# A change to a kernel

A Trainium2 kernel in raw Bass. Each change is traced through the code before it is run; then its result is given, and at the end why.

## The inputs

From the reference program:

~~~python
kernel_name = 'mk_prb_d2_jaxref_r8_2f1d19'
~~~

The reference program's inputs, by name, type and shape:

~~~text
L0_attn_x: float32 [8, 512, 128]
L0_attn_Wq: float32 [128, 128]
L0_attn_bq: float32 [128]
L0_attn_Wk: float32 [2, 128, 128]
L0_attn_bk: float32 [2, 128]
L0_attn_Wv: float32 [2, 128, 128]
L0_attn_bv: float32 [2, 128]
L0_attn_Wo: float32 [128, 128]
L0_attn_bo: float32 [128]
L0_attn_ln_g: float32 [128]
L0_attn_ln_b: float32 [128]
L0_ffn_router_w: float32 [8, 128]
L0_ffn_router_b: float32 [8]
L0_ffn_expert_w: float32 [8, 128, 128]
L0_ffn_expert_b: float32 [8, 128]
L1_attn_wq: float32 [128, 128]
L1_attn_wk: float32 [128, 128]
L1_attn_wv: float32 [128, 128]
L1_attn_wgq: float32 [128, 64]
L1_attn_wgk: float32 [128, 64]
L1_attn_wgv: float32 [128, 64]
L1_attn_r_out_w: float32 [64, 128]
L1_attn_gate_local_w: float32 [16, 8]
L1_attn_gate_remote_w: float32 [16, 8]
L1_attn_w_out: float32 [128, 128]
L1_ffn_gate_w: float32 [8, 128]
L1_ffn_w1: float32 [8, 128, 512]
L1_ffn_b1: float32 [8, 512]
L1_ffn_w2: float32 [8, 512, 128]
L1_ffn_b2: float32 [8, 128]
~~~

## The kernel

This version passes the check below. Parts that the changes do not touch are left out, as marked.

~~~python
from contextlib import ExitStack
import concourse.bass as bass
from concourse import mybir
F32 = mybir.dt.float32
BF16 = mybir.dt.bfloat16
I32 = mybir.dt.int32
ALU = mybir.AluOpType
ACT = mybir.ActivationFunctionType
AX = mybir.AxisListType.X
P = 128
EPS = 1e-5
NEG = -1e30
# ... lines 13 to 15 left out
        self.eng, self.sem, self.n = eng, sem, 0
# ... lines 17 to 28 left out
def build(nc, d, out, sorted0, sorted1, ydram):
    B, S, C = d["L0_attn_x"].shape
# ... lines 31 to 34 left out
    H, LH, HD, W, NL = 16, 8, 8, 32, 64
    T = S // P
    NT = B * T
# ... lines 38 to 42 left out
    NB = S // W
# ... lines 44 to 51 left out
    with ctx:
        def sb(name, shape, dt=F32):
            return ctx.enter_context(nc.sbuf_tensor(name, shape, dt))
        def sem(name):
            return ctx.enter_context(nc.semaphore(name))
        x_all = sb("x_all", [P, NT, C])
        xr_all = sb("xr_all", [P, NT, ROW])
        xnT_all = sb("xnT_all", [C, B * (W + S)])
# ... lines 60 to 74 left out
        eye32 = sb("eye32", [P, W], BF16)
        negs = sb("negs", [P, G * W], BF16)
        later = sb("later", [P, W])
        m_prev = sb("m_prev", [P, G, W])
        m_cur = sb("m_cur", [P, G, W])
# ... lines 80 to 138 left out
        def view(n, parts=P, dt=F32):
            a = arena[0:parts, at[0]:at[0] + n]
            at[0] += n
            assert at[0] <= limit[0], at[0]
            return a if dt == F32 else a.bitcast(dt)
        psum = ctx.enter_context(nc.psum_tensor("psum", [P, 8, 512], F32))
# ... lines 145 to 169 left out
        s_slot = sem("s_slot")
# ... lines 171 to 175 left out
        def alone(eng):
            eng.sem_inc(s_alone, 1)
# ... lines 178 to 180 left out
        def xnT(b, lo=0, hi=S):
            return xnT_all[:, b * (W + S) + W + lo:b * (W + S) + W + hi]
# ... lines 183 to 194 left out
        def x_loads(sp):
            for b in range(B):
                sp.dma_start(x_all[:, b * T:(b + 1) * T, :], x_v[:, b * T:(b + 1) * T, :]).then_inc(s_x[b], 16)
# ... lines 198 to 238 left out
        def setup_pool(g):
# ... lines 240 to 244 left out
            ch.after(g.memset(xnT_all[:, :].rearrange("p (b n) -> p b n", b=B)[:, :, 0:W], 0.0))
            ch.after(g.memset(pre_row, 0.0))
            ch.after(g.memset(block1[:, :], 1.0))
            ch.after(g.memset(bmask[:, :, :], float(S) ** -2))
# ... lines 249 to 278 left out
            for g4 in range(G):
                q = slice(W * g4, W * g4 + W)
                keep(eye32[:, :], [[-1, W]], -W * g4, 1, 1.0, ALU.not_equal)
                keep(later[q, :], [[1, W]], -1, -1)
                keep(m_prev[q, :, :], [[0, G], [-1, W]], -1, 1)
                keep(m_cur[q, :, :], [[0, G], [1, W]], 0, -1)
# ... lines 285 to 318 left out
        def setup_act(act):
            act.wait_ge(s_w, 16 * N_W)
            act.wait_ge(s_tr, 1)
            act.activation(rwT[:, :, :].rearrange("p a e -> p (a e)"), psum[:, 4, 2 * C:2 * C + 2 * E],
                           ACT.Copy).then_inc(s_seta, 1)
            act.activation(woT[:, :], psum[:, 4, C:2 * C], ACT.Copy).then_inc(s_seta, 1)
            act.activation(wog[:, :], psum[:, 4, C:2 * C], ACT.Copy, scale=lng[:, 0:1]).then_inc(s_seta, 1)
            act.activation(b1T[:, :], psum[:, 4, 3 * C:3 * C + E * FC], ACT.Copy).then_inc(s_seta, 1)
            act.wait_ge(s_tr, 2)
            act.activation(weT, psum[:, 5:7, :].rearrange("p a (b c) -> p (a b) c", c=C), ACT.Copy).then_inc(s_seta, 1)
# ... lines 329 to 365 left out
        def layer1_dve(v):
# ... lines 367 to 372 left out
            ch.after(v.tensor_scalar(wgk[:, 0:LAT], wgk[:, 0:LAT], NL / S, None, ALU.mult))
            ch.after(v.tensor_scalar(wgv[:, :], wgv[:, :], NL / S, None, ALU.mult))
# ... lines 375 to 381 left out
        def batch(bt):
            return bt[0] + bt[1] * 2
# ... lines 384 to 399 left out
        def norm_dve(v, layer):
            def statistics(i):
                ch = Chain(v, s_chain)
                tiles = [i * 2 * T + t for t in range(2 * T)]
                if layer:
                    for t, n in enumerate(tiles):
                        if t % T == 0:
                            v.wait_ge(s_yl[t // T], 16 * (i + 1))
                        xt = flat(x_all, n)
# ... lines 409 to 413 left out
                for t, n in enumerate(tiles):
                    if not layer and t % T == 0:
                        v.wait_ge(s_x[n // T], 16)
                    ch.after(v.bn_stats(flat(st_all, n), flat(x_all, n)))
# ... lines 418 to 427 left out
            def rows(i):
# ... lines 429 to 431 left out
                alone(v)
                ch.link(v.reciprocal(rs, rs))
                ch.link(v.scalar_tensor_tensor(out=m, in0=m, scalar=-0.5, in1=rs, op0=ALU.mult, op1=ALU.mult))
                for b in (2 * i, 2 * i + 1):
                    for t in range(T):
                        n = b * T + t
                        ins = v.tensor_scalar(xr_all[:, n, 0:C], flat(x_all, n), rstd[:, n:n + 1], mean[:, n:n + 1],
# ... lines 439 to 457 left out
        def norm_pe(pe, layer):
            def stage(pe, prev, cur):
                if cur:
                    b = batch(cur)
# ... lines 462 to 469 left out
                if prev:
                    b = batch(prev)
# ... lines 472 to 477 left out
        def norm_act(act, layer):
# ... lines 479 to 482 left out
            def channels(i):
                for b in (2 * i, 2 * i + 1):
                    act.wait_ge(s_tp, B * layer + b + 1)
                    act.activation(xnT(b), psum[:, b % 2, :], ACT.Copy).then_inc(s_xT, 1)
# ... lines 487 to 496 left out
        def routing_dve(v, layer):
# ... lines 498 to 556 left out
            ch.link(v.tensor_scalar(dst2[:, :], dst2[:, :], float(P), None, ALU.mult))
            ch.link(v.tensor_tensor(rd[:, :, :], rd[:, :, :], dst2[:, :].unsqueeze(1).to_broadcast([P, NT, E]),
                                    ALU.add))
            for c, m in ((0, m1), (1, m2))[:layer + 1]:
                ch.link(v.tensor_tensor(rc[:, :, :], rd[:, :, :], m[:, :, :], ALU.mult))
                ch.link(v.tensor_reduce(slotf[:, :], rc[:, :, :], AX, ALU.add))
                ch.link(v.tensor_copy(slot[:, c, :], slotf[:, :]))
            c4 = cmp_[:, 0:nt * E].rearrange("p (k e) -> p k e", e=E)
            ch.link(v.tensor_tensor(c4, kidx[:, 0:nt].unsqueeze(2).to_broadcast([P, nt, E]),
                                    src2[:, :].unsqueeze(1).to_broadcast([P, nt, E]), ALU.is_ge))
            ch.link(v.tensor_reduce(kexp[:, 0:nt], c4, AX, ALU.add))
            ch.link(v.tensor_scalar(expert[:, layer, 0:nt], kexp[:, 0:nt], float(E - 1), None, ALU.min))
            ch.restart()
            v.engine_nop().then_inc(s_slot, 1)
        def routing_act(act, layer):
            act.wait_ge(s_rt, 3 * layer + 1)
            act.activation(ex[:, :, :], ra[:, :, :], ACT.Exp).then_inc(s_rex, 1)
        def routing_pe(pe, layer):
            pe.wait_ge(s_rt, 3 * layer + 2)
            m = mb[:, :, :].rearrange("p t e -> p (t e)")
            pe.matmul(psum[:, 6, 0:NT * E], lower[:, :], m, start=True, stop=True)
            pe.matmul(psum[:, 7, 0:NT * E], onesb[:, 0:P], m, start=True, stop=True).then_inc(s_rps, 1)
        def scatter_pool(g, layer, choice, dst):
            g.wait_ge(s_slot, layer + 1)
            g.wait_ge(s_xn, B * (layer + 1))
            g.wait_ge(s_pre[layer], 16)
            if layer and not choice:
                g.tensor_copy(xr_all[:, :, C:C + 1], gate[:, 0, :].unsqueeze(2)).then_inc(s_ids, 1)
                g.wait_ge(s_ids, 1)
            for t in range(NT):
                if layer:
                    g.wait_ge(c_sxr, (choice * NT + t) // 6 + 1)
                elif t < 2 * B:
                    g.wait_ge(a_zqr, 2 + t // 2)
                g.indirect_dma_start(out=dst, out_offset=bass.IndirectOffsetOnAxis(ap=slot[:, choice, t:t + 1], axis=0),
                                     in_=xr_all[:, t, :], in_offset=None, bounds_check=dst.shape[0] - 1,
                                     oob_is_err=False).then_inc(s_sc, 16)
        NKN = T * NK * H
        NQN = T * H
        NN = NKN + NQN
        NG = C + 1
        limit[0] = SPACE + E * F
        start_views()
        a_uk = view(B * 2 * S)
        a_zqs = view(B * S)
        a_nn = view(B * NN)
        both = at[0]
        a_uq = [view(S) for _ in range(2)]
        a_tk = [view(2 * S) for _ in range(2)]
        a_sq = [view(S) for _ in range(2)]
        a_k2 = view(2 * S)
        assert at[0] - both <= 6600
        start_views(both)
        a_kh = [view(2 * S).rearrange("p (t k c) -> p t k c", t=T, k=NK) for _ in range(2)]
        a_G = view(2 * NG).rearrange("p (k c) -> p k c", k=NK)
        a_GT = view(2 * C).rearrange("p (k c) -> p k c", k=NK)
        a_s = view(2 * C).rearrange("p (k c) -> p k c", k=NK)
# ... lines 614 to 626 stand in the diff
        limit[0] = SPACE
        small = [cmp_[:, k:k + n] for k, n in ((0, NKN), (NKN, NQN), (NKN + NQN, NQN), (NKN + 2 * NQN, T),
                                               (NKN + 2 * NQN + T, T), (NKN + 2 * NQN + 2 * T, T))]
        a_kn, a_rq, a_ve, a_rl, a_nb = small[0], small[1:3], small[3], small[4], small[5]
        (a_q, a_tqr, a_uqr, a_zqr, a_sqr, a_nsq, a_nsu, a_k, a_tkr, a_ukr, a_k2r, a_red, a_root, b_all) = (
# ... lines 632 to 666 stand in the diff
            for j in range(4):
# ... lines 668 to 679 stand in the diff
            if n is not None and n > 0:
                group_pe_products(pe, n - 1)
            if n is not None and n < NGR:
                group_pe_transposes(pe, n)
        def group_act(act, n):
            if n is not None and n < NGR:
                act.wait_ge(g_xTp, n + 1)
                act.activation(g_xT, psum[:, 1, :], ACT.Copy).then_inc(g_xTr, 1)
        def group_scattered(eng, n):
            if n >= 0:
                eng.wait_ge(g_sc[n % GID], (n // GID + 1) * 64)
        def group_numbers(v, n):
            r = n % 2
            v.wait_ge(g_ld[r], (n // 2 + 1) * 16)
            group_scattered(v, n - GID)
            v.tensor_copy(g_id[n % GID].unsqueeze(2), g_x[r][:, :, C + 1:C + 2].bitcast(I32)).then_inc(g_idr, 1)
        def group_results(v, n):
            v.wait_ge(g_yp, n + 1)
            group_scattered(v, n - GY)
            v.tensor_tensor(g_y[n % GY], psum[:, 3, :].rearrange("p (j c) -> p j c", j=4), g_w[n % 2][:, :, 1, :],
                            ALU.add).then_inc(g_yr, 1)
        def group_dve(v, n):
            if n is not None and n > 0:
                group_results(v, n - 1)
            if n is not None and n < NGR:
                group_numbers(v, n)
        def group_pool(g, n):
            if n is None or n == 0:
                return
            n -= 1
            g.wait_ge(g_idr, n + 1)
            g.wait_ge(g_yr, n + 2)
            for j in range(4):
                g.indirect_dma_start(out=ydram, out_offset=bass.IndirectOffsetOnAxis(
                    ap=g_id[n % GID][:, j:j + 1], axis=0), in_=g_y[n % GY][:, j, :], in_offset=None,
                    bounds_check=ydram.shape[0] - 1, oob_is_err=False).then_inc(g_sc[n % GID], 16)
        def feat_pe(pe, prev, cur):
            if cur:
                b, r = batch(cur), cur[0] % 2
                pe.wait_ge(a_uqr, b + 1)
                pe.matmul(psum[:, r, :], b3[:, 0:C], onesb[:, :], start=True, stop=False)
                pe.matmul(psum[:, r, :], wqT[:, :], xnT(b), start=False, stop=True).then_inc(a_q, 1)
                pe.wait_ge(a_ukr, b + 1)
                for t in range(T):
                    o = psum[:, 2 + 2 * r + t // 2, (t % 2) * 2 * C:(t % 2 + 1) * 2 * C]
                    pe.matmul(o, onesb[:, 0:P], b3[:, C:3 * C], start=True, stop=False)
                    mm = pe.matmul(o, xnT(b, t * P, (t + 1) * P), wkT[:, :], start=False, stop=True)
                mm.then_inc(a_k, 1)
            if prev:
                b, r = batch(prev), prev[0] % 2
                pe.wait_ge(a_sqr, b + 1)
                pe.wait_ge(a_nsu, b + 1)
                for t in range(T):
                    mm = pe.matmul(psum[:, 6 + r, t * H:(t + 1) * H], a_sq[r][:, t * P:(t + 1) * P],
                                   block1[:, :], start=True, stop=True)
                mm.then_inc(a_nsq, 1)
        def keys_psum(r):
            return psum[:, 2 + 2 * r:4 + 2 * r, :].rearrange("p a c -> p (a c)")
        def feat_tanh(act, cur):
            b, r = batch(cur), cur[0] % 2
            act.wait_ge(a_q, b + 1)
            act.wait_ge(a_zqr, b + 1)
            act.activation(a_uq[r], psum[:, r, :], ACT.Tanh, scale=0.5).then_inc(a_tqr, 1)
            act.wait_ge(a_k, b + 1)
            act.wait_ge(a_ukr, b + 1)
            act.activation(a_tk[r], keys_psum(r), ACT.Tanh, scale=0.5).then_inc(a_tkr, 1)
        def feat_act(act, prev, cur):
            if cur and prev:
                feat_tanh(act, cur)
            if prev:
                b = batch(prev)
                act.wait_ge(a_ukr, b + 3)
                act.wait_ge(a_red, b + 1)
                act.activation(a_k2, a_uk[:, bass.ds(b * 2 * S, 2 * S)], ACT.Square, bias=1.0).then_inc(a_k2r, 1)
            if cur:
                b, r = batch(cur), cur[0] % 2
                act.wait_ge(a_uqr, b + 3)
                act.wait_ge(a_nsq, b)
                act.activation(a_sq[r], a_uq[r], ACT.Square, bias=1.0).then_inc(a_sqr, 1)
        def feat_dve(v, prev, cur):
            if cur:
                b, r = batch(cur), cur[0] % 2
# ... lines 762 to 765 left out
                v.tensor_scalar(a_zqs[:, bass.ds(b * S, S)], a_uq[r], 1.0, None, ALU.add).then_inc(a_zqr, 1)
                v.wait_ge(a_tkr, b + 1)
                v.scalar_tensor_tensor(out=a_uk[:, bass.ds(b * 2 * S, 2 * S)], in0=a_tk[r], scalar=1.0,
                                       in1=keys_psum(r), op0=ALU.add, op1=ALU.mult).then_inc(a_ukr, 1)
            if prev:
                b, r = batch(prev), prev[0] % 2
                v.wait_ge(a_k2r, b + 1)
                v.tensor_reduce(a_nn[:, bass.ds(b * NN, NKN)], a_k2.rearrange("p (n e) -> p n e", e=HD), AX,
                                ALU.add).then_inc(a_red, 1)
                v.wait_ge(a_nsq, b + 2)
                v.tensor_copy(a_nn[:, bass.ds(b * NN + NKN, NQN)], psum[:, 6 + r, 0:NQN]).then_inc(a_nsu, 1)
        def roots_act(act):
            act.wait_ge(a_red, 1 + B)
            act.wait_ge(a_nsu, 2 + B)
            act.activation(a_nn[:, 0:NN], a_nn[:, 0:NN], ACT.Sqrt).then_inc(a_root, 1)
            act.activation(a_nn[:, NN:B * NN], a_nn[:, NN:B * NN], ACT.Sqrt).then_inc(a_rest, 1)
        def roots_dve(v):
            v.wait_ge(a_root, 1)
            v.tensor_scalar(a_nn[:, 0:NN], a_nn[:, 0:NN], 2e-6, None, ALU.add).then_inc(a_root, 1)
            v.wait_ge(a_root, 2)
            v.wait_ge(a_zqr, 2 + B)
            v.wait_ge(a_sqr, B)
            v.sem_inc(b_all, 1)
        def rest_dve(v):
            v.wait_ge(a_rest, 1)
            v.tensor_scalar(a_nn[:, NN:B * NN], a_nn[:, NN:B * NN], 2e-6, None, ALU.add).then_inc(a_rest, 1)
            v.wait_ge(a_rest, 2)
        def state_pe(pe, three, two, one, mid, behind):
            if two:
                b, r = batch(two), two[0] % 2
                pe.wait_ge(b_gs, b + 1)
                for k in range(NK):
                    mm = pe.transpose(psum[:, 2, k * C:(k + 1) * C], a_G[:, k, 0:C], ident[:, :])
                mm.then_inc(b_gt, 1)
                pe.wait_ge(b_gts, b + 1)
                for k in range(NK):
                    mm = pe.matmul(psum[:, 2, 2 * C + k * C:2 * C + (k + 1) * C], a_GT[:, k, :], wvT[:, k, :],
                                   start=True, stop=True)
                mm.then_inc(b_st, 1)
            if mid is not None and mid > 0:
                group_pe_products(pe, mid - 1)
            if three:
                b = batch(three)
                pe.wait_ge(b_on, b + 1)
                for t in range(T):
                    mm = pe.transpose(psum[:, 6, t * P:(t + 1) * P], a_on[:, t, :], ident[:, :])
                mm.then_inc(b_oTp, 1)
            if two:
                b, r = batch(two), two[0] % 2
                pe.wait_ge(b_bd, b + 1)
                alone(pe)
                for t in range(T):
                    mm = pe.matmul(psum[:, 4, t * C:(t + 1) * C], a_zqs[:, b * S + t * P:b * S + (t + 1) * P],
                                   a_bd, start=True, stop=True)
                mm.then_inc(b_out, 1)
            if mid is not None and mid < NGR:
                group_pe_transposes(pe, mid)
# ... lines 823 to 829 stand in the diff
                    mm = pe.matmul(psum[:, 7, t * C:(t + 1) * C], a_oT[:, t * P:(t + 1) * P], wog[:, :],
                                   start=False, stop=(t == T - 1), skip_group_check=True)
                mm.then_inc(b_wo, 1)
            if one:
                b, r = batch(one), one[0] % 2
                pe.wait_ge(b_kh, b + 1)
                for k in range(NK):
                    for t in range(T):
                        mm = pe.matmul(psum[:, 0, k * NG:(k + 1) * NG], a_kh[r][:, t, k, :],
                                       xr_all[:, bass.ds(b * T + t, 1), 0:NG].rearrange("p a c -> p (a c)"),
                                       start=(t == 0), stop=(t == T - 1))
                mm.then_inc(b_g, 1)
            group_pe_step(pe, behind)
        def state_act(act, three, two, one, mid, behind):
            if two:
                b, r = batch(two), two[0] % 2
                act.wait_ge(b_gt, b + 1)
                act.activation(a_GT.rearrange("p k c -> p (k c)"), psum[:, 2, 0:2 * C],
                               ACT.Copy).then_inc(b_gts, 1)
            if three:
                b, r = batch(three), three[0] % 2
                act.wait_ge(b_rl, b + 1)
                for t in range(T):
                    ins = act.activation(a_on[:, t, :], a_o[r][:, t, :], ACT.Identity, bias=a_nb[:, t:t + 1],
                                         scale=a_rl[:, t:t + 1])
                ins.then_inc(b_on, 1)
# ... lines 856 to 866 stand in the diff
                act.activation(a_G.rearrange("p k c -> p (k c)"), psum[:, 0, 0:2 * NG],
                               ACT.Copy).then_inc(b_gs, 1)
            if two:
                b = batch(two)
                act.wait_ge(b_ve, b + 1)
                act.activation(a_ve[:, :], a_ve[:, :], ACT.Sqrt).then_inc(b_sq, 1)
            group_act(act, behind)
        def state_dve(v, three, two, one, mid, behind):
            ch = Chain(v, s_chain)
            if three:
                v.wait_ge(b_sq, batch(three) + 1)
                ch.link(v.reciprocal(a_rl[:, :], a_ve[:, :]))
                v.scalar_tensor_tensor(out=a_nb[:, :], in0=mv4[:, :, 0], scalar=-1.0, in1=a_rl[:, :], op0=ALU.mult,
                                       op1=ALU.mult).then_inc(b_rl, 1)
                v.wait_ge(b_rl, batch(three) + 1)
            if one:
                b, r = batch(one), one[0] % 2
                ch.after(v.reciprocal(a_kn[:, :], a_nn[:, bass.ds(b * NN, NKN)]))
                ch.after(v.reciprocal(a_rq[r][:, :], a_nn[:, bass.ds(b * NN + NKN, NQN)]))
            if two:
                b, r = batch(two), two[0] % 2
                v.wait_ge(b_st, b + 1)
                for k in range(NK):
                    ch.after(v.scalar_tensor_tensor(out=a_s[:, k, :], in0=bv_bc[:, k, :],
                                                    scalar=a_G[:, k, C:C + 1],
                                                    in1=psum[:, 2, 2 * C + k * C:2 * C + (k + 1) * C],
                                                    op0=ALU.mult, op1=ALU.add))
                ch.sync()
                ch.link(v.tensor_tensor(a_s[:, 0, :], a_s[:, 0, :], a_s[:, 1, :], ALU.mult))
                v.tensor_tensor(a_bd, a_s[:, 0, :], bmask[:, :, :].rearrange("p h e -> p (h e)"),
                                ALU.mult).then_inc(b_bd, 1)
                v.wait_ge(b_bd, b + 1)
            alone(v)
            ch.sync()
            if one:
                b, r = batch(one), one[0] % 2
                v.scalar_tensor_tensor(out=a_kh[r].rearrange("p t k (h e) -> p (t k h) e", e=HD),
                                       in0=a_uk[:, bass.ds(b * 2 * S, 2 * S)].rearrange("p (n e) -> p n e", e=HD),
                                       scalar=1.0, in1=a_kn[:, :].unsqueeze(2).to_broadcast([P, NKN, HD]),
                                       op0=ALU.add, op1=ALU.mult).then_inc(b_kh, 1)
                v.wait_ge(b_kh, b + 1)
                if b == 0:
                    rest_dve(v)
            if mid is not None and mid > 0:
                group_results(v, mid - 1)
            if two:
                b, r = batch(two), two[0] % 2
                v.wait_ge(b_out, b + 1)
                ch.link(v.tensor_tensor(a_o[r].rearrange("p t (h e) -> p (t h) e", e=HD),
                                        psum[:, 4, :].rearrange("p (h e) -> p h e", e=HD),
                                        a_rq[r][:, :].unsqueeze(2).to_broadcast([P, T * H, HD]), ALU.mult))
                for t in range(T):
                    ch.after(v.bn_stats(st4[:, t, :], a_o[r][:, t, :]))
                ch.sync()
                for t in range(T):
# ... lines 922 to 927 stand in the diff
                group_numbers(v, mid)
# ... lines 929 to 952 stand in the diff
        def y0_loads(sp):
            for n in range(NGR - GID, NGR):
                group_scattered(sp, n)
            for b in range(B):
                if b >= 2:
                    sp.wait_ge(s_yu, b - 1)
                sp.dma_start(yl[b % 2], y_v[:, 0, b * T:(b + 1) * T, :]).then_inc(s_yl[b % 2], 16)
        start_views()
        W2 = 2 * W
        XP = W + S
        HE = G * (HD + 1)
        c_kz = [view(G * XP).rearrange("p (h n) -> p h n", h=G) for _ in range(2)]
        c_gq = [view(S) for _ in range(2)]
        c_gk = [view(LH * NL).rearrange("p (n h) -> p n h", h=LH) for _ in range(2)]
        c_gv = [view(G * LH * (HD + 1)).rearrange("p (j h e) -> p j h e", j=G, h=LH) for _ in range(2)]
        c_lg = view(S)
        c_p = [view(512) for _ in range(2)]
        c_lsx = [view(512) for _ in range(2)]
        c_sx = [view(512) for _ in range(2)]
        c_pp = [view(512) for _ in range(2)]
        c_pc = [view(512) for _ in range(2)]
        c_lp = [view(512) for _ in range(2)]
        c_lpT = [view(512) for _ in range(2)]
        c_rem = view(T * LAT)
        c_rT = view(T * LAT)
        c_xp = view(NL)
        c_t = [view(T * 2 * H).rearrange("p (a n) -> p a n", a=2) for _ in range(2)]
        c_mx = view(H)
        c_lmx = view(LH)
        c_rs = view(2 * H)
        c_lrs = view(2 * LH)
        c_v = [view((NB + 1) * G * HE).rearrange("p (n g h e) -> p n g h e", n=NB + 1, g=G, h=G) for _ in range(2)]
        c_q = [mix0[:, k * S:(k + 1) * S] for k in range(2)]
        c_xp8 = cmp_[:, 0:NL * LH]
        c_cb, c_cbT = mix0[:, 2 * S:3 * S], mix0[:, 3 * S:4 * S]
        wv_h = wv1[:, :].rearrange("p (g h e) -> p h g e", g=G, h=G)
        first = ["Q", "K", "V", "G", "GX", "GQ"]
        even = ["L0", "L1", "T0", "T1", "-remT", "LT0", "LT1", "-remo", "O0", "+Q", "+K"]
        odd = ["L2", "L3", "T2", "T3", "-cbT", "LT2", "LT3", "O1", "-out", "+V", "+G", "+GX", "+GQ"]
        def ring_uses():
            seq = [(n, 0) for n in first]
            for b in range(B):
                for n in even + odd:
                    owner = b + (n[0] == "+") - (n[0] == "-")
                    if 0 <= owner < B:
                        seq.append((n.lstrip("+-"), owner))
            seq += [(n, B - 1) for n in ("remT", "remo", "cbT", "out")]
            return {use: k for k, use in enumerate(seq)}
        M1, ME = 3, 7
        z_add = [sem(f"z_add{b}") for b in range(B)]
        uses_of = ring_uses()
        r_rdy = [sem(f"r_rdy{n}") for n in range(4)]
        r_free = [sem(f"r_free{n}") for n in range(4)]
        (c_init, c_xpr, c_sr, c_sxr, c_pr, c_lpr, c_cbr) = (
            sem(n) for n in "c_init c_xpr c_sr c_sxr c_pr c_lpr c_cbr".split())
        def slot_of(name, b):
            k = uses_of[name, b]
# ... lines 1010 to 1017 left out
        def attn1_init(g):
# ... lines 1019 to 1021 left out
            for n in range(NGR - GID, NGR):
                group_scattered(g, n)
            step = S // NL
            for r in range(2):
                ch.link(g.memset(c_kz[r][:, :, 0:W], 0.0))
                q = c_gq[r][LAT:P, :]
                ch.link(g.memset(q, 1.0))
                ch.link(g.affine_select(out=q, in_=q, compare_op=ALU.is_ge, fill=0.0, base=0,
                                        pattern=[[1, S]], channel_multiplier=-step))
                ch.link(g.affine_select(out=q, in_=q, compare_op=ALU.is_ge, fill=0.0,
                                        base=step - 1, pattern=[[-1, S]], channel_multiplier=step))
# ... lines 1033 to 1037 left out
                for h in range(G):
                    ch.link(g.memset(c_v[r][W * h:W * h + W, :, :, h, HD:HD + 1], 1.0))
# ... lines 1040 to 1042 left out
        def attn1_pe(pe):
# ... lines 1044 to 1048 left out
            def project(name, b):
# ... lines 1050 to 1054 left out
                if name == "V":
                    for n in range(NB):
                        for h in range(G):
                            mm = pe.matmul(o[W * h:W * h + W, n * W:(n + 1) * W], xnT(b, n * W, (n + 1) * W),
                                           wv_h[:, h, :, :], start=True, stop=True, skip_group_check=True)
                elif name == "G":
                    for n in range(NB):
                        k, t = n % G, n // G
                        og = o[W * k:W * k + W, 0:T * 2 * H].rearrange("p (a t h) -> p a t h", a=2, t=T)
                        mm = pe.matmul(og[:, :, t, :], xnT(b, n * W, (n + 1) * W),
# ... lines 1065 to 1120 left out
            def scores(u):
# ... lines 1122 to 1129 left out
                for tt in range(2):
                    for k in range(G):
                        n = (2 * s + tt) * G + k
                        for g in range(G):
                            row = slice(W * g, W * g + W)
                            mm = pe.matmul(psum[W * k:W * k + W, g, tt * 256:(tt + 1) * 256],
                                           c_q[b % 2][row, n * W:(n + 1) * W], c_kz[b % 2][row, :, n * W:n * W + W2],
                                           start=True, stop=(n > 0), skip_group_check=True)
                        if n == 0:
                            for g in range(G):
                                row = slice(W * g, W * g + W)
                                o = psum[0:W, g, 0:256].rearrange("p (h c m) -> p h c m", h=G, c=2)
# ... lines 1142 to 1163 left out
            def values(b, s):
                o, rdy = begin(f"O{s}", b)
                emptied(pe, "V", b)
                for tt in range(2):
                    t = 2 * s + tt
                    emptied(pe, f"T{t}", b)
                    for g in range(G):
                        for c, part in enumerate((c_pp, c_pc)):
                            for k in range(G):
                                n = t * G + k
                                at_ = tt * G * HE + g * HE
                                pe.matmul(o[W * k:W * k + W, at_:at_ + HE],
                                          part[t % 2][:, g * P + k * W:g * P + (k + 1) * W],
# ... lines 1177 to 1251 left out
        def attn1_act(act):
            def queries(b):
                if b < B:
                    o, free = filled(act, "Q", b)
                    act.activation(c_q[b % 2], o, ACT.Copy).then_inc(free, 1)
            def keys(b):
                if b < B:
                    o, free = filled(act, "K", b)
                    for h in range(G):
                        ins = act.activation(c_kz[b % 2][:, h, W:XP], o, ACT.Copy, scale=head_m[:, h:h + 1])
                    ins.then_inc(free, 1)
            def window_values(b):
                if b < B:
                    o, free = filled(act, "V", b)
                    for h in range(G):
                        row = slice(W * h, W * h + W)
                        ins = act.activation(c_v[b % 2][row, 1:NB + 1, :, h, 0:HD],
                                             o[row, :].rearrange("p (n g e) -> p n g e", n=NB, g=G), ACT.Copy)
# ... lines 1270 to 1304 left out
            def pooled_rows(b):
                if b < B:
                    act.wait_ge(c_xpr, 2 * b + 1)
                    act.activation(c_xp8.rearrange("p (n h) -> p n h", h=LH),
                                   c_xp.unsqueeze(2).to_broadcast([C, NL, LH]), ACT.Copy).then_inc(c_xpr, 1)
            def latent_queries(b):
                if b < B:
                    o, free = filled(act, "GQ", b)
                    act.activation(c_gq[b % 2][0:LAT, :], o[0:LAT, :], ACT.Copy).then_inc(free, 1)
# ... lines 1314 to 1325 left out
            def latent_turned(b, t):
                o, free = filled(act, f"LT{t}", b)
                n = (t + 1) * P
                act.activation(c_lpT[t % 2][:, 0:n], o[:, 0:n], ACT.Copy).then_inc(free, 1)
            def remote(name, b):
                if b >= 0:
                    o, free = filled(act, name, b)
                    dst = c_rT if name == "remT" else c_cbT
                    act.activation(dst, o[:, 0:T * LAT if name == "remT" else S], ACT.Copy).then_inc(free, 1)
# ... lines 1335 to 1369 left out
        def attn1_dve(v):
# ... lines 1371 to 1384 left out
            def window_softmax(u):
# ... lines 1386 to 1388 left out
                for tt in range(2):
# ... lines 1390 to 1392 left out
                    ch.link(v.copy_predicated(cur, later[:, :].bitcast(I32).unsqueeze(1).unsqueeze(1)
                                              .to_broadcast([P, G, G, W]), sv[:, :, :, 0, :]))
# ... lines 1395 to 1398 left out
                    v.tensor_tensor(c_sx[tt].rearrange("p (g h m) -> p g h m", g=G, h=G), cur,
                                    mx.unsqueeze(3).to_broadcast([P, G, G, W]), ALU.subtract).then_inc(c_sxr, 1)
# ... lines 1401 to 1412 left out
            def split(b, t):
                o, free = filled(v, f"T{t}", b)
                ov = o.rearrange("p (g q) -> p g q", g=G)
                for part, m in ((c_pp, m_prev), (c_pc, m_cur)):
                    ins = v.tensor_tensor(part[t % 2].rearrange("p (g q) -> p g q", g=G), ov,
                                          m[:, :, :].rearrange("p k q -> p (k q)").unsqueeze(1).to_broadcast([P, G, P]),
                                          ALU.mult)
                ins.then_inc(free, 1)
# ... lines 1421 to 1447 left out
            def mixed(b):
# ... lines 1449 to 1455 left out
                split(b, 0)
                tiles.go(2 + 2 * (b == M1))
                split(b, 1)
# ... lines 1459 to 1467 left out
                split(b, 2)
                tiles.go(2)
                split(b, 3)
# ... lines 1471 to 1474 left out
            def onto_stream(b):
# ... lines 1476 to 1480 left out
                xb = x_all[:, b * T:(b + 1) * T, :]
                v.tensor_tensor(xb, xb, o.rearrange("p (t c) -> p t c", t=T), ALU.add).then_inc(free, 1)
# ... lines 1483 to 1486 left out
            for b in range(B):
# ... lines 1488 to 1492 left out
                split(b, 0)
                split(b, 1)
# ... lines 1495 to 1500 left out
                split(b, 2)
                split(b, 3)
# ... lines 1503 to 1515 left out
        f_xb = [xnT_all[:, h * FX * ROW:(h + 1) * FX * ROW].rearrange("p (j c) -> p j c", j=FX)
                for h in range(RING // FX)]
        f_x = [f_xb[r // FX][:, r % FX, :] for r in range(RING)]
        f_y = [xnT_all[:, RING * ROW + r * C:RING * ROW + (r + 1) * C] for r in range(4)]
        assert RING * ROW + 4 * C <= M1 * (W + S) and 7 * F + 2 * P <= NT * ROW
        f_id = [sb(f"f_id{r}", [P, 2], I32) for r in range(RING)]
        f_xTp, f_xTr, f_hp, f_hTr, f_yp, f_yr, f_idr, f_yb = (
            sem(n) for n in "f_xTp f_xTr f_hp f_hTr f_yp f_yr f_idr f_yb".split())
# ... lines 1524 to 1538 left out
        def expert_of(eng, k):
            return eng.value_load(expert[0:1, 1, bass.ds(k, 1)], min_val=0, max_val=E - 1)
# ... lines 1541 to 1543 left out
        def ffn_sp(sp):
            sv = sorted1.rearrange("(n p) c -> p n c", p=P)
            def step(k):
                t = tile(k, -2)
                if t:
# ... lines 1549 to 1552 left out
                    sp.dma_start(f_w1[rr % 4], w1[:, bass.ds(e, 1), :].rearrange("p a f -> p (a f)")).then_inc(
# ... lines 1554 to 1562 left out
        def ffn_pe(pe):
            def step(k):
# ... lines 1565 to 1583 left out
                if t:
# ... lines 1585 to 1589 left out
                    for j in range(FC):
                        mm = pe.matmul(psum[:, 3, 0:C], f_hT[n % 3][:, j * P:(j + 1) * P],
                                       w2[:, bass.ds(e * FC + j, 1), :].rearrange("p a f -> p (a f)"),
# ... lines 1593 to 1595 left out
        def ffn_act(act):
            def step(k):
                t = tile(k, 1)
                if t:
                    n, u, rr = t
                    act.wait_ge(f_xTp, n + 1)
                    act.activation(f_xT[rr % 2], psum[:, 0, 0:P], ACT.Copy).then_inc(f_xTr, 1)
                t = tile(k, 0)
                if t:
# ... lines 1605 to 1607 left out
                    for j in range(FC):
                        ins = act.activation(f_hT[n % 3][:, j * P:(j + 1) * P],
                                             psum[:, 1 + rr % 2, j * P:(j + 1) * P], ACT.Relu,
                                             bias=b1T[:, bass.ds(e * FC + j, 1)])
                    ins.then_inc(f_hTr, 1)
            return Tiles(step)
        def ffn_dve(v):
            def step(k):
# ... lines 1616 to 1623 left out
                if t:
# ... lines 1625 to 1629 left out
                    v.tensor_tensor(f_y[rr % 4], psum[:, 3, 0:C],
                                    b2_bc[:, bass.ds(e, 1), :].rearrange("p a f -> p (a f)"),
# ... lines 1632 to 1636 left out
        def ffn_pool(g):
            def step(k):
                t = tile(k, 0)
                if t:
                    n, u, rr = t
                    g.wait_ge(f_idr, n + 1)
                    alone(g)
                    g.wait_ge(f_yr, n + 1)
                    alone(g)
                    g.indirect_dma_start(out=ydram, out_offset=bass.IndirectOffsetOnAxis(
# ... lines 1647 to 1656 left out
        def last_pool(g):
            rows_out(g)
            tail, body = list(range(ME - 1, B)), list(range(ME - 1))
            for k in range(2):
                for b in tail + body:
                    if k == 0 and b == 0:
                        _, _, free, n = slot_of("out", ME - 2)
                        g.wait_ge(free, n)
                    if k:
                        g.wait_ge(z_add[b], 16)
                    g.dma_start(x_all[:, b * T:(b + 1) * T, :], y_v[:, k, b * T:(b + 1) * T, :],
                                accum_op=ALU.add).then_inc(z_add[b], 16)
        def last_sp(sp):
            for b in range(B):
                sp.wait_ge(z_add[b], 32)
                if b >= ME - 1:
                    _, _, free, n = slot_of("out", b)
                    sp.wait_ge(free, n)
                sp.dma_start(out_v[:, b * T:(b + 1) * T, :], x_all[:, b * T:(b + 1) * T, :]).then_inc(s_out, 16)
            sp.wait_ge(s_out, 16 * B)
        block = ctx.enter_context(nc.Block())
        @block.sync
        def _(sp):
            x_loads(sp)
            late_loads(sp)
            group_loads(sp)
            sp.wait_ge(s_phase, 3)
            sp.wait_ge(b_xu, 1 + B)
            y0_loads(sp)
            sp.dma_start(w1, d["L1_ffn_w1"].rearrange("e h f -> h e f")).then_inc(s_w3, 16)
            sp.wait_ge(s_sc, 16 * NT * 3)
            sp.wait_ge(c_sr, 2 * M1)
            sp.wait_ge(c_xpr, 2 * M1)
            sp.wait_ge(s_w3, 48)
            ffn_sp(sp)
            last_sp(sp)
        @block.gpsimd
        def _(g):
            setup_pool(g)
            biases_pool(g)
            scatter_pool(g, 0, 0, sorted0)
            states(g, state_pool)
            attn1_init(g)
            scatter_pool(g, 1, 0, sorted1)
            ids1(g)
            scatter_pool(g, 1, 1, sorted1)
            ffn_pool(g)
            last_pool(g)
        @block.scalar
        def _(act):
            setup_loads(act)
            norm_act(act, 0)
            routing_act(act, 0)
            feat_tanh(act, (0, 0))
            two_deep(act, feat_act)
            roots_act(act)
            states(act, state_act)
            phase_end(act, 1)
            norm_act(act, 1)
            phase_end(act, 2)
            act.wait_ge(c_init, 1)
            act.wait_ge(s_l1, 1)
            attn1_act(act)
# ... lines 1720 to 1726 stand in the diff
            v.wait_ge(s_bp, 2 * N_BP)
            two_deep(v, feat_dve)
            roots_dve(v)
            states(v, state_dve)
            layer1_dve(v)
            phase_end(v, 1)
            v.wait_ge(s_sc, 16 * NT)
            v.wait_ge(b_xu, 1 + B)
            norm_dve(v, 1)
            phase_end(v, 2)
            v.wait_ge(c_init, 1)
            attn1_dve(v)
        @block.tensor
        def _(pe):
            setup_pe(pe)
            pe.wait_ge(s_seta, 1)
            norm_pe(pe, 0)
            setup_pe_bias(pe)
            pe.wait_ge(s_const, 3)
            pe.wait_ge(s_seta, N_SETA)
            pe.wait_ge(s_setv, N_SETV)
            pe.wait_ge(s_bp, N_BP)
            pe.wait_ge(s_lgu, 1)
            feat_pe(pe, None, (0, 0))
            routing_pe(pe, 0)
            two_deep(pe, feat_pe, True)
            pe.wait_ge(s_w2, 16 * N_W2)
            pe.wait_ge(s_bp, 2 * N_BP)
            states(pe, state_pe)
            phase_end(pe, 1)
            pe.wait_ge(s_stat, NP2 + 1)
            unused_products(pe, 28)
            norm_pe(pe, 1)
            phase_end(pe, 2)
            pe.wait_ge(c_init, 1)
            pe.wait_ge(s_l1, 1)
            pe.wait_ge(s_lgu, 2)
            attn1_pe(pe)
_INS = ["L0_attn_x", "L0_attn_Wq", "L0_attn_bq", "L0_attn_Wk", "L0_attn_bk", "L0_attn_Wv", "L0_attn_bv",
        "L0_attn_Wo", "L0_attn_bo", "L0_attn_ln_g", "L0_attn_ln_b", "L0_ffn_router_w", "L0_ffn_router_b",
        "L0_ffn_expert_w", "L0_ffn_expert_b", "L1_attn_wq", "L1_attn_wk", "L1_attn_wv", "L1_attn_wgq",
        "L1_attn_wgk", "L1_attn_wgv", "L1_attn_r_out_w", "L1_attn_gate_local_w", "L1_attn_gate_remote_w",
        "L1_attn_w_out", "L1_ffn_gate_w", "L1_ffn_w1", "L1_ffn_b1", "L1_ffn_w2", "L1_ffn_b2"]
def kernel(**inputs):
    import numpy as np
    import concourse.bacc as bacc
    from concourse.bass_utils import run_bass_kernel_spmd
    nc = bacc.Bacc("TRN2", target_bir_lowering=False, num_devices=1)
    arrays, d = {}, {}
    for name in _INS:
        a = np.ascontiguousarray(inputs[name])
        arrays[f"in_{name}_dram"] = a
        d[name] = nc.dram_tensor(f"in_{name}_dram", a.shape, mybir.dt.from_np(a.dtype), kind="ExternalInput").ap()
    shape = inputs["L0_attn_x"].shape
    rows = shape[0] * shape[1]
    experts = inputs["L0_ffn_router_w"].shape[0]
# ... lines 1783 to 1789 left out
~~~

## The check

Each version is built for the chip and then run in the instruction-level simulator with its race detector on. The run must end, and the outputs must be finite and agree with the reference within bounds. A version can fail by a data race, a semaphore race, a deadlock, NaN or inf, wrong values, a read of memory that it has not written, or a refusal by the build. The simulator fills memory that was never written with NaN and refuses most reads of bytes that still belong to an earlier tile. The race detector takes semaphore waits and drains, with what follows from them, as order. Queue order serves between TensorE's matmuls and transposes, except in the row-tile case below; on another engine it does not order a compute instruction's write after an earlier compute instruction's read, whatever the distance. It also counts as data races, when nothing orders them, two engines on one PSUM bank and 32-partition quadrant, reads included; two matmuls from different row tiles of one tiling mode into one bank and quadrant; and two Pool instructions in which different Q7 cores both read or both write the same 16 partitions, the cores being counted from each operand's start partition. A wait on an engine's compute instruction covers its earlier compute instructions. Most reads of SBUF or PSUM bytes last written under another tensor's name are refused, padding included.

## Change 1, to the kernel above

~~~diff
--- before.py
+++ after.py
@@ -614,13 +614,14 @@
         a_bd = view(C)
         a_on = view(S).rearrange("p (t c) -> p t c", t=T)
         a_oT = view(S)
-        a_w = view(S)
         g_xT = view(4 * P)
         a_o = [view(S).rearrange("p (t c) -> p t c", t=T) for _ in range(2)]
         assert at[0] - both <= 6600
         start_views(both + 6600)
         g_x = [view(4 * ROW).rearrange("p (j c) -> p j c", j=4) for _ in range(2)]
         g_w = [view(8 * C).rearrange("p (j a c) -> p j a c", j=4, a=2) for _ in range(2)]
+        g_w.append(xnT_all[:, :].rearrange("p (b n) -> p b n", b=B)[:, 4:8, W:W + 2 * C]
+                   .rearrange("p j (a c) -> p j a c", a=2))
         GY, GID = 4, 4
         g_y = [xnT(b).rearrange("p (j c) -> p j c", j=4) for b in range(GY)]
         g_id = [view(4, dt=I32) for _ in range(GID)]
@@ -632,35 +633,41 @@
             sem(n) for n in ("a_q a_tqr a_uqr a_zqr a_sqr a_nsq a_nsu a_k a_tkr a_ukr a_k2r a_red a_root "
                              "b_all").split())
         a_rest = sem("a_rest")
-        (b_kh, b_g, b_gs, b_gt, b_gts, b_st, b_bd, b_out, b_ve, b_sq, b_rl, b_on, b_oTp, b_oTs, b_wo, b_w, b_xu) = (
+        (b_kh, b_g, b_gs, b_gt, b_gts, b_st, b_bd, b_out, b_ve, b_sq, b_rl, b_on, b_oTp, b_oTs, b_wo, b_xu) = (
             sem(n) for n in ("b_kh b_g b_gs b_gt b_gts b_st b_bd b_out b_ve b_sq b_rl b_on b_oTp b_oTs b_wo "
-                             "b_w b_xu").split())
+                             "b_xu").split())
         (g_xTp, g_xTr, g_yp, g_yr) = (sem(n) for n in "g_xTp g_xTr g_yp g_yr".split())
         g_ld = [sem(f"g_ld{r}") for r in range(2)]
         g_idr = sem("g_idr")
-        g_wl = [sem(f"g_wl{r}") for r in range(2)]
+        g_wl = [sem(f"g_wl{r}") for r in range(3)]
         g_sc = [sem(f"g_sc{r}") for r in range(GID)]
         NGR = NT0 // 4
         assert NGR == B + 2
         def group_loads(sp):
             sp.wait_ge(s_w2, 16 * N_W2)
             sp.wait_ge(s_seta, N_SETA)
+            sp.wait_ge(s_slot, 1)
+            for grp in range(3):
+                group_weights(sp, grp)
             sp.wait_ge(s_sc, 16 * NT)
             for grp in range(NGR):
-                group_load(sp, grp)
-        def group_load(sp, g):
+                group_rows(sp, grp)
+                if grp >= 3:
+                    group_weights(sp, grp)
+        def group_rows(sp, g):
             if g >= 2:
                 sp.wait_ge(g_xTp, g - 1)
                 sp.wait_ge(g_idr, g - 1)
             sp.dma_start(g_x[g % 2], sorted0.rearrange("(n p) c -> p n c", p=P)[:, 4 * g:4 * g + 4, :]).then_inc(
                 g_ld[g % 2], 16)
-            if g >= 2:
-                sp.wait_ge(g_yr, g)
+        def group_weights(sp, g):
+            if g >= 3:
+                sp.wait_ge(g_yr, g - 1)
             for j in range(4):
                 e = sp.value_load(expert[0:1, 0, 4 * g + j:4 * g + j + 1], min_val=0, max_val=E - 1)
-                sp.dma_start(g_w[g % 2][:, j, :, :].rearrange("p a c -> p (a c)"),
+                sp.dma_start(g_w[g % 3][:, j, :, :].rearrange("p a c -> p (a c)"),
                              mix0_e[:, bass.ds(e, 1), :, :].rearrange("p o a c -> p (o a c)")).then_inc(
-                    g_wl[g % 2], 16)
+                    g_wl[g % 3], 16)
         def group_pe_transposes(pe, n):
             r = n % 2
             pe.wait_ge(g_ld[r], (n // 2 + 1) * 16)
@@ -668,12 +675,11 @@
                 mm = pe.transpose(psum[:, 1, j * P:(j + 1) * P], g_x[r][:, j, 0:C], ident[:, :])
             mm.then_inc(g_xTp, 1)
         def group_pe_products(pe, n):
-            r = n % 2
-            pe.wait_ge(g_wl[r], (n // 2 + 1) * 64)
+            pe.wait_ge(g_wl[n % 3], (n // 3 + 1) * 64)
             pe.wait_ge(g_xTr, n + 1)
             pe.wait_ge(g_yr, n + 1)
             for j in range(4):
-                mm = pe.matmul(psum[:, 3, j * C:(j + 1) * C], g_xT[:, j * P:(j + 1) * P], g_w[r][:, j, 0, :], start=True,
+                mm = pe.matmul(psum[:, 3, j * C:(j + 1) * C], g_xT[:, j * P:(j + 1) * P], g_w[n % 3][:, j, 0, :], start=True,
                                stop=True)
             mm.then_inc(g_yp, 1)
         def group_pe_step(pe, n):
@@ -823,7 +829,7 @@
             if three:
                 b = batch(three)
                 pe.wait_ge(b_oTs, b + 1)
-                pe.wait_ge(b_w, b + 1)
+                pe.wait_ge(b_xu, b + 1)
                 pe.matmul(psum[:, 7, :], onesb[:, 0:P], b3[:, 3 * C:4 * C].unsqueeze(1).to_broadcast([P, T, C]),
                           start=True, stop=False, skip_group_check=True)
                 for t in range(T):
@@ -856,11 +862,6 @@
                 act.wait_ge(b_oTp, b + 1)
                 act.activation(a_oT, psum[:, 6, :], ACT.Copy).then_inc(b_oTs, 1)
             group_act(act, mid)
-            if three:
-                b = batch(three)
-                act.wait_ge(b_wo, b + 1)
-                act.wait_ge(b_xu, b + 1)
-                act.activation(a_w, psum[:, 7, :], ACT.Copy).then_inc(b_w, 1)
             if one:
                 b, r = batch(one), one[0] % 2
                 act.wait_ge(b_g, b + 1)
@@ -922,6 +923,11 @@
                     ch.after(v.bn_aggr(mv4[:, t, :], st4[:, t, :]))
                 ch.sync()
                 v.tensor_scalar(a_ve[:, :], mv4[:, :, 1], EPS, None, ALU.add).then_inc(b_ve, 1)
+            if three:
+                b = batch(three)
+                v.wait_ge(b_wo, b + 1)
+                xb = x_all[:, b * T:(b + 1) * T, :]
+                v.tensor_tensor(xb, xb, psum[:, 7, :].rearrange("p (t c) -> p t c", t=T), ALU.add).then_inc(b_xu, 1)
             alone(v)
             ch.restart()
             if mid is not None and mid < NGR:
@@ -929,24 +935,16 @@
             group_dve(v, behind)
         def state_pool(g, three, two, one, mid, behind):
             group_pool(g, mid)
-            if three:
-                b = batch(three)
-                g.wait_ge(b_w, b + 2)
-                alone(g)
-                xb = x_all[:, bass.ds(b * T, T), :]
-                g.tensor_tensor(xb, xb, a_w.rearrange("p (t c) -> p t c", t=T), ALU.add).then_inc(b_xu, 1)
             group_pool(g, behind)
-        FIRST = 2
         def states(eng, stage):
             def one_of(n, count=B):
                 return (n, 0) if 0 <= n < count else None
-            mid = behind = None
             nxt = 0
             for k in range(B + 2):
                 mid, behind = None, None
-                if k > FIRST and nxt <= NGR:
+                if k >= 2 and nxt <= NGR:
                     mid, nxt = nxt, nxt + 1
-                if (k - FIRST) % 2 == (1 if k > FIRST else 0) and k >= FIRST and nxt < NGR:
+                if k >= 2 and nxt < NGR:
                     behind, nxt = nxt, nxt + 1
                 stage(eng, one_of(k - 2), one_of(k - 1), one_of(k), mid, behind)
             assert nxt == NGR + 1
@@ -1720,7 +1718,7 @@
         @block.vector
         def _(v):
             for s, n in [(a_uqr, 2), (a_zqr, 2), (a_ukr, 2),
-                         (a_nsu, 2), (a_nsq, 1), (a_red, 1), (b_w, 1), (b_xu, 1), (g_yr, 1)]:
+                         (a_nsu, 2), (a_nsq, 1), (a_red, 1), (b_xu, 1), (g_yr, 1)]:
                 v.sem_inc(s, n)
             norm_dve(v, 0)
             routing_dve(v, 0)
~~~

### Trace

1. Hunks in order.
 - Views: `a_w` (S columns) goes. `g_w` gains a third buffer inside `xnT_all`, batches 4..7, columns W..W+2C.
 - Semaphores: `b_w` goes; `g_wl` has three members.
 - `group_loads`: waits on `s_slot`, issues weights of groups 0..2 before the `s_sc` wait, then rows of each group and weights from group 3.
 - `group_pe_products`: index n % 3.
 - `state_pe`: bank 7 is guarded by `b_xu`.
 - `state_act`: the copy of bank 7 goes.
 - `state_dve`: adds bank 7 into `x_all`, increments `b_xu`.
 - `state_pool`: loses the add.
 - `states`: two groups per stage from k = 2.
 - Vector block: `b_w` seed goes.

2. Shapes of the new `g_w[2]`. `xnT(b)` starts at column `b * (W + S) + W`, so with W = 32, S = 512 and C = 128 the view covers the first 256 columns of `xnT(4)` to `xnT(7)`. Each `g_w[2][:, j, :, :]` is 256 contiguous fp32 columns, the same size as the 2C source slice. `g_y` takes `xnT(0)` to `xnT(3)`, so those two do not overlap. The shape is legal for a DMA and for a matmul operand.

3. Bank 7 chain. The seed is `b_xu` = 1. For b = 0, PE's `pe.wait_ge(b_xu, b + 1)` passes; PE writes bank 7 and raises `b_wo` to 1; DVE waits `b_wo` >= 1, reads bank 7, raises `b_xu` to 2. For b = 1 PE needs 2, and for b = 7 it needs 8, which the add of b = 6 gives. PE and DVE therefore alternate on the bank. VectorE may read PSUM, and only one tensor input is there. The removed `b_w` waits guarded only `a_w` and this bank.

4. `x_all` moves from Pool to DVE. `v.wait_ge(b_xu, 1 + B)` before `norm_dve(v, 1)` and `sp.wait_ge(b_xu, 1 + B)` still wait for 9 = 1 + 8, which is reached. That count closes.

5. Can the stage now deadlock? DVE waits `b_wo` before `group_numbers(v, mid)`. PE reaches the products of `three` after `group_pe_transposes(pe, mid)`, which needs `g_ld`. `group_rows(mid)` needs `g_xTp` and `g_idr` at mid - 1, meaning group mid - 2, numbered in an earlier stage. Before it on SP, `group_weights(mid - 1)` needs `g_yr` >= mid - 2, which with the seed means results through group mid - 4. No edge returns to the current stage.

6. Group schedule. k = 2: mid 0, behind 1; k = 3: 2 and 3; k = 4: 4 and 5; k = 5: 6 and 7; k = 6: 8 and 9; k = 7: mid = 10, nxt = 11, and no behind since 11 < 10 fails. With B = 8 and NGR = 10 the assert `nxt == NGR + 1` holds. SP for group 3: rows 3, then weights 3 with `g_yr` >= 2, so the result of group 0 exists, as the reuse of `g_w[0]` requires. For group 9, `g_yr` >= 8 gives results through group 6, the last user of slot 0. Reuse in the ring closes. The `g_wl` targets are 64, 128, 192, 256 for slot 0 over groups 0, 3, 6, 9, each load issued after the previous product.

7. First write of each slot. Slots 0 and 1 lie past `both + 6600`; the feature views are asserted to end there, so feature work does not touch them. What earlier arena views covered those columns is left out.

8. First write of slot 2: who still reads `xnT(4)` to `xnT(7)`? `feat_pe` reads `xnT(b)` for every batch: `pe.matmul(psum[:, r, :], wqT[:, :], xnT(b), ...)` and the keys `xnT(b, t * P, (t + 1) * P)`. The DMA of group 2 writes columns 0..255 of batches 4..7. Its waits are `s_w2`, `s_seta`, `s_slot` >= 1, plus nothing in `group_weights`, whose wait is under `if g >= 3`.

9. Does `s_slot` = 1 come after the feature stage? DVE runs `norm_dve(v, 0)`, `routing_dve(v, 0)`, then `two_deep(v, feat_dve)`; the increment `v.engine_nop().then_inc(s_slot, 1)` ends `routing_dve`. PE runs `feat_pe(pe, None, (0, 0))`, `routing_pe(pe, 0)`, then `two_deep(pe, feat_pe, True)`. At `s_slot` = 1 PE is certain only to have finished batch 0's projections and routing. Batch 4's Q matmul waits `a_uqr` >= 5; with a seed of 2 this needs feature progress from engines whose work for that stage follows, so `feat_pe` cannot have read batches 4..7 yet.

10. Do the other waits order it? `s_seta` is incremented in `setup_act` from set-up copies that wait `s_w` and `s_tr`, which is not feature work in the printed lines. `s_w2` counts loads in `late_loads`, whose lines are left out; PE needs it only before `states`, and nothing printed ties it to a feature matmul. The old order came from `sp.wait_ge(s_sc, 16 * NT)`: the scatters wait `a_zqr` up to 2 + 15 // 2 = 9, meaning seven feature batches. That wait now stands after the three early weight loads.

11. Is there order the other way, with the reads after the DMA? `feat_pe` never waits `g_wl[2]`; only `group_pe_products` does, later. So the DMA write and PE's reads of `xnT(4)` to `xnT(7)` are unordered. The Trainium skill's page on DMA states that a semaphore wait happens on the issuing sequencer before dispatch, so SP's program order adds nothing relative to PE. Also, `xnT(4..7)` was written by `channels` in `norm_act`; routing comes after that, so the overwritten data is live normalised input.

12. Consequence beyond the race: a few short loads can land before batch 4's projections, which would then multiply expert weights in place of normalised rows. That gives wrong values too, though the detector sees the conflicting accesses first.

13. Weighing. The bank 7 handover, the counts and the schedule close. The one open fault is `g_w[2]` of group 2, written from SP once `s_slot` = 1 while `feat_pe` has still to read the same columns. Only a late wait hidden in `late_loads` could close it. Forecast: a data race on `xnT_all` between the SP weight DMA and TensorE.

Verdict before the run: it fails with a data race (chance of passing: 11 in 100).

### Result

The version failed with a data race.

~~~text
RaceCondition: Single-core race (core 0)
READ(xnT_all) without proper synchronization with prior op WRITE(xnT_all) that updates g_wl2 to 16, but this READ only waited on g_wl2 >= 0. The prior op is SDMA packets on HWDGE queue of SP (qSPDynamicHW) engines 0,1,2,3,4,5,6,7,8,9,10,11,12,13,14,15 (#32 on engine 0).
Prior Instruction I-223 :  SP DMACopy out=[dt.float32@xnT_all_set+2208:[[4352, 128], [1, 256]]] in=[dt.float32@mix0_set:R[SP_tmp_221][[2048, 128], [1, 256]]] queue=qSPDynamicHW mode=Copy oob_is_err=True cce_op=AluOpType.bypass single_packet=False ant_dge_precooked=False  update:S[g_wl2]+=16
Current Instruction I-10660 :  PE Matmult out=[dt.float32@psum_set:[[4096, 128], [1, 512]]] in=[dt.float32@xnT_all_set+2208:[[4352, 128], [1, 512]], dt.float32@wqT_set:[[128, 128], [1, 128]]] start_tensor_calc=False stop_tensor_calc=True tile_size=(128, 128) tile_position=(0, 0)  update:S[a_q]++1
~~~

## Trying a fix

Steps 8 to 11 found it: I-223 writes offset 2208 = 4 * 544 + 32, the start of `xnT(4)`, before Q matmul I-10660 reads it. The DMA must wait for `a_k` >= B, covering every feature read. Separately, `group_results` still indexes the three-slot ring with `g_w[n % 2]`.

~~~diff
--- before.py
+++ after.py
@@ -649,4 +649,6 @@
             sp.wait_ge(s_slot, 1)
             for grp in range(3):
+                if grp == 2:
+                    sp.wait_ge(a_k, B)
                 group_weights(sp, grp)
             sp.wait_ge(s_sc, 16 * NT)
@@ -703,5 +705,5 @@
             v.wait_ge(g_yp, n + 1)
             group_scattered(v, n - GY)
-            v.tensor_tensor(g_y[n % GY], psum[:, 3, :].rearrange("p (j c) -> p j c", j=4), g_w[n % 2][:, :, 1, :],
+            v.tensor_tensor(g_y[n % GY], psum[:, 3, :].rearrange("p (j c) -> p j c", j=4), g_w[n % 3][:, :, 1, :],
                             ALU.add).then_inc(g_yr, 1)
         def group_dve(v, n):
~~~

`a_k` has no printed seed and rises once per batch after its Q and key matmuls, so 8 puts every feature read before the slot 2 load. Features need nothing that SP issues later, so no deadlock should follow. With `n % 3`, the bias matches its weights, and `g_yr` guards reuse. The remaining risk is the early loads of slots 0 and 1: left-out arena views, or late writes to `mix0`. That leaves a pass likely. Chance of passing: 77 in 100.

The patched version passed the check.

The run found neither a race nor wrong values in the patched version, which was not run on a chip. The patch cures both faults, though neither hunk was run alone. Group 2's weights now wait for the last feature projection, while those of groups 0 and 1 may still be issued before it. "The DMA must wait for `a_k` >= B" is too strong: `a_ukr` >= 2 + B follows the same reads and would also serve.

## Why change 1 failed

The rule, from the message and the check, is that a DMA write and an engine's read of the same bytes need order from semaphore waits or drains, or what follows from them. Before the change `g_w` lay only in arena views, so no load of group weights touched `xnT_all`.

A chip would be harmed too: the Trainium skill's overview page says that engines run in parallel and synchronize only through semaphores. An early load would replace live normalised input.

The trace in hindsight. Steps 8 to 11 decided it, with the right cause. Step 6's "Reuse in the ring closes" is false: in the failing version `group_results` still reads `g_w[n % 2][:, :, 1, :]`, so group 2 adds from `g_w[0]`, which belongs to groups 0, 3, 6 and 9. Group 3's load there needs only `g_yr` >= 2, the result of group 0. Step 13's "The one open fault" falls with it. No run shown reaches the wrong sums that this fault would give; the patched version mends it with `n % 3`.

Step 10's "The old order came from" needs a limit: the `s_sc` wait did hold the old weight loads behind the query features of seven batches, but those loads did not write `xnT_all`, and the wait leaves batch 6's key reads and batch 7's reads uncovered.

Step 10 left `late_loads` open; the message shows that it gave no order.

To carry over. When a ring gains a buffer borrowed from another tensor, check that the first load is ordered after the last reader of the borrowed bytes, and that every user of the ring, bias reads included, takes the new modulus.
